# A change to a kernel

A Trainium2 kernel in Tile. Each change is traced through the code before it is run; then its result is given, and at the end why.

## The reference

~~~python
import numpy as np
import jax
import jax.numpy as jnp
def _softmax(x, axis=-1):
    return jax.nn.softmax(x, axis=axis)
def _gelu(x):
    return jax.nn.gelu(x, approximate=True)
def _silu(x):
    return jax.nn.silu(x)
def _sigmoid(x):
    return jax.nn.sigmoid(x)
def _layernorm(x, axis=-1, eps=1e-05):
    m = jnp.mean(x, axis=axis, keepdims=True)
    v = jnp.var(x, axis=axis, keepdims=True)
    return (x - m) / jnp.sqrt(v + eps)
def _scatter_add(tgt, idx, src, axis=0):
    return tgt.at[idx].add(src)
def _segment_sum(src, seg, n):
    return jax.ops.segment_sum(src, seg, n)
kernel_name = 'mk_gnn_preln_d1_gnn_r8_c1a144'
def setup_inputs(seed: int=0):
    np.random.seed(seed)
    _w = jnp.asarray
    def _rec_inputs():
        import jax
        import jax.numpy as jnp
        _gk = jax.random.key(seed)
        x = -0.0005121 + 1.001 * jax.random.normal(jax.random.fold_in(_gk, 1), (12500, 64), jnp.float32)
        _s = jax.random.randint(jax.random.fold_in(_gk, 2), (200000,), 0, 12500, jnp.int32)
        _d = jax.random.randint(jax.random.fold_in(_gk, 3), (200000,), 0, 12500, jnp.int32)
        _loop = jnp.arange(12500, dtype=jnp.int32)
        src = jnp.concatenate([_s, _d, _loop])
        dst = jnp.concatenate([_d, _s, _loop])
        _o = jnp.argsort(dst, stable=True)
        src = src[_o]
        dst = dst[_o]
        edge_attr_32 = -9.77346e-05 + 0.999888 * jax.random.normal(jax.random.fold_in(_gk, 12), (412500, 32), jnp.float32)
        return (x, src, dst, edge_attr_32)
    x, src, dst, edge_attr_32 = _rec_inputs()
    def _L0_gnn_setup():
        import jax, jax.numpy as jnp
        import numpy as np
        N_NODES = 6250
        N_EDGES = 200000
        NODE_DIM = 64
        EDGE_DIM = 32
        UNITS = 64
        def _glorot(key, shape):
            fan_in, fan_out = (shape[0], shape[1])
            lim = jnp.sqrt(6.0 / (fan_in + fan_out))
            return jax.random.uniform(key, shape, jnp.float32, -lim, lim)
        key = jax.random.key(seed)
        ks = jax.random.split(key, 16)
        msg_in = 2 * NODE_DIM + EDGE_DIM
        upd_in = NODE_DIM + UNITS
        return {'node_features': jax.random.normal(ks[0], (N_NODES, NODE_DIM), jnp.float32), 'edge_features': jax.random.normal(ks[1], (N_EDGES, EDGE_DIM), jnp.float32), 'senders': jax.random.randint(ks[2], (N_EDGES,), 0, N_NODES, jnp.int32), 'receivers': jnp.sort(jax.random.randint(ks[3], (N_EDGES,), 0, N_NODES, jnp.int32)), 'W1': _glorot(ks[4], (msg_in, UNITS)), 'b1': jnp.zeros((UNITS,), jnp.float32), 'W2': _glorot(ks[5], (UNITS, UNITS)), 'b2': jnp.zeros((UNITS,), jnp.float32), 'Wa1': _glorot(ks[6], (msg_in, UNITS)), 'ba1': jnp.zeros((UNITS,), jnp.float32), 'Wa2': _glorot(ks[7], (UNITS, 1)), 'ba2': jnp.zeros((1,), jnp.float32), 'Wu1': _glorot(ks[8], (upd_in, UNITS)), 'bu1': jnp.zeros((UNITS,), jnp.float32), 'Wu2': _glorot(ks[9], (UNITS, UNITS)), 'bu2': jnp.zeros((UNITS,), jnp.float32)}
    _L0_gnn_all = _L0_gnn_setup()
    _L0_gnn_in = {k: v for k, v in _L0_gnn_all.items() if k in ('W1', 'b1', 'W2', 'b2', 'Wa1', 'ba1', 'Wa2', 'ba2', 'Wu1', 'bu1', 'Wu2', 'bu2')}
    del _L0_gnn_all
    return {'x': x, 'src': src, 'dst': dst, 'edge_attr_32': edge_attr_32, 'L0_gnn_W1': _L0_gnn_in['W1'], 'L0_gnn_b1': _L0_gnn_in['b1'], 'L0_gnn_W2': _L0_gnn_in['W2'], 'L0_gnn_b2': _L0_gnn_in['b2'], 'L0_gnn_Wa1': _L0_gnn_in['Wa1'], 'L0_gnn_ba1': _L0_gnn_in['ba1'], 'L0_gnn_Wa2': _L0_gnn_in['Wa2'], 'L0_gnn_ba2': _L0_gnn_in['ba2'], 'L0_gnn_Wu1': _L0_gnn_in['Wu1'], 'L0_gnn_bu1': _L0_gnn_in['bu1'], 'L0_gnn_Wu2': _L0_gnn_in['Wu2'], 'L0_gnn_bu2': _L0_gnn_in['bu2']}
def reference(x, src, dst, edge_attr_32, L0_gnn_W1, L0_gnn_b1, L0_gnn_W2, L0_gnn_b2, L0_gnn_Wa1, L0_gnn_ba1, L0_gnn_Wa2, L0_gnn_ba2, L0_gnn_Wu1, L0_gnn_bu1, L0_gnn_Wu2, L0_gnn_bu2):
    import jax
    import jax.numpy as jnp
    def _L0_gnn_ref(node_features, edge_features, senders, receivers, W1, b1, W2, b2, Wa1, ba1, Wa2, ba2, Wu1, bu1, Wu2, bu2):
        import jax, jax.numpy as jnp
        import numpy as np
        N_NODES = 6250
        N_EDGES = 200000
        NODE_DIM = 64
        EDGE_DIM = 32
        UNITS = 64
        def _glorot(key, shape):
            fan_in, fan_out = (shape[0], shape[1])
            lim = jnp.sqrt(6.0 / (fan_in + fan_out))
            return jax.random.uniform(key, shape, jnp.float32, -lim, lim)
        act = jax.nn.swish
        msg_in = jnp.concatenate([node_features[senders], node_features[receivers], edge_features], axis=-1)
        messages = act(msg_in @ W1 + b1) @ W2 + b2
        att_logits = act(msg_in @ Wa1 + ba1) @ Wa2 + ba2
        att = jax.nn.softmax(att_logits, axis=0)
        messages = messages * att
        aggregated = jax.ops.segment_sum(messages, receivers, num_segments=node_features.shape[0])
        upd_in = jnp.concatenate([node_features, aggregated], axis=-1)
        return act(upd_in @ Wu1 + bu1) @ Wu2 + bu2
    h = jnp.maximum(_layernorm(x, axis=-1), 0.0)
    x = x + _L0_gnn_ref(h, edge_attr_32, src, dst, L0_gnn_W1, L0_gnn_b1, L0_gnn_W2, L0_gnn_b2, L0_gnn_Wa1, L0_gnn_ba1, L0_gnn_Wa2, L0_gnn_ba2, L0_gnn_Wu1, L0_gnn_bu1, L0_gnn_Wu2, L0_gnn_bu2)
    return x
~~~

## The kernel

This version passes the check below. Parts that the changes do not touch are left out, as marked.

~~~python
from contextlib import ExitStack
import concourse.bass as bass
import concourse.tile as tile
from concourse import bass_isa, mybir
from concourse._compat import with_exitstack
from concourse.masks import make_identity
F32 = mybir.dt.float32
I32 = mybir.dt.int32
AF = mybir.ActivationFunctionType
ALU = mybir.AluOpType
AX = mybir.AxisListType
ENG = mybir.EngineType
PSUM = bass.MemoryType.PSUM
DRAM = bass.MemoryType.DRAM
P = 128
EP = 128
D = 64
DE = 32
U = 64
C = 2 * U
S1 = U + 1
K = 8
G = 16
R = 32
SHIFT = 8
W = R + SHIFT
WR = 64
H = K // 2
E2 = H * EP
B = 4
NQ = 4
NC = 8
TABLES = 4
EVERY = 3
PHASE = 1
SLOTS = (((0, 24), (24, 24)), ((48, 24), (72, 12)), ((84, 24), (108, 20)))
ROUND = 12582912.0
WIDE = 128
EPS = 1e-5
NEG = -3.0e38
BIG = 3.0e38
PARTS = [("pair", 4 * C), ("we", C), ("bias", C), ("wu2h", 2 * D), ("wa2", U), ("bu2", D), ("w_bu", U),
         ("w2b", U), ("wu1a", U), ("wu2", D), ("ba2", 1), ("w_bup", 2 * U), ("bu1", 1)]
HALVED = 4
WHY = "a receiver's number; windows past the last node are padded"
@with_exitstack
def gnn_kernel(ctx: ExitStack, tc: tile.TileContext, n_edges, x, src, src_row, dst, dst_row, first, edge,
               weights, out):
    nc = tc.nc
    NB = x.shape[0] // P
    T = src.shape[1]
    NG = T // K
    NP = NB * P
    CB = 14 if NB % 14 == 0 else 2
    full = n_edges // EP
    const = ctx.enter_context(tc.tile_pool(name="const", bufs=1))
    dram = ctx.enter_context(tc.tile_pool(name="dram", bufs=1, space=DRAM))
    ts_d = dram.tile([NP, C], F32, name="ts_d")
    tr_d = dram.tile([NP + WR, C], F32, name="tr_d")
    hT_d = dram.tile([2 * D, NB // 2, P], F32, name="hT_d")
    bu_d = dram.tile([U, NB, P], F32, name="bu_d")
    NT = -(-NB // NC)
    bq_d = dram.tile([NT, P, P // 2 * NC], F32, name="bq_d")
    xb_d = dram.tile([NT, P, NC * D], F32, name="xb_d")
    ident = const.tile([P, P], F32, name="ident")
    make_identity(nc, ident)
    w_all = const.tile([P, sum(n for _, n in PARTS)], F32, name="w_all")
    part, at = {}, 0
    for name, n in PARTS:
        part[name] = w_all[:, at:at + n]
        at += n
    nh = sum(n for _, n in PARTS[:HALVED])
    w_pair = part["pair"].rearrange("p (r n) -> p r n", r=2)
# ... lines 74 to 79 left out
    src_full = const.tile([P, T], I32, name="src_sb")
    src_sb = src_full[:EP]
    base_sb = const.tile([1, NG + 1], I32, name="base_sb")
    iota_w = const.tile([P, 2, W], F32, name="iota_w")
    nc.gpsimd.iota(iota_w, pattern=[[-SHIFT, 2], [1, W]], base=0, channel_multiplier=0,
                   allow_small_or_imprecise_dtypes=True)
    iota_p = const.tile([P, 1], F32, name="iota_p")
# ... lines 87 to 89 left out
    real = const.tile([EP, K], F32, name="real")
# ... lines 91 to 93 left out
    unreal = const.tile([EP, K], F32, name="unreal")
    nc.vector.tensor_scalar(unreal, real, 1.0, BIG, op0=ALU.subtract, op1=ALU.mult)
    zero = const.tile([P, P], F32, name="zero")
    nc.vector.memset(zero, 0.0)
    dloc = const.tile([EP, T], F32, name="dloc")
    bj = const.tile([P, NG, 2], F32, name="bj")
    hT = const.tile([2 * D, NB // 2, P], F32, name="hT")
    far = const.tile([EP, 3], F32, name="far")
    wrong = const.tile([EP, 1], I32, name="wrong")
    gather = ctx.enter_context(tc.tile_pool(name="gather", bufs=7))
    with tc.tile_pool(name="node1", bufs=1) as node1, \
            tc.tile_pool(name="node", bufs=2) as node, \
            tc.tile_pool(name="node_ps", bufs=2, space=PSUM) as node_ps:
        x_v = x.rearrange("(p b) d -> p b d", b=NB)
        sizes = [8] + [min(CB, NB - 16 - c) for c in range(0, NB - 16, CB)] + [8] if NB > 16 else [NB]
        chunks = [(sum(sizes[:i]), n) for i, n in enumerate(sizes)]
        xcs = []
        for c, n in chunks:
            xc = node.tile([P, CB, D], F32, name="xc", bufs=min(len(chunks), 8))[:, :n, :]
            nc.sync.dma_start(xc, x_v[:, c:c + n, :])
            xcs.append(xc)
            if c == chunks[min(1, len(chunks) - 1)][0]:
                nc.sync.dma_start(w_all[:, :nh], weights[:, :nh])
                nc.sync.dma_start(w_all[:, nh:], weights[:, nh:])
        nc.sync.dma_start(src_full, src)
        nc.sync.dma_start(base_sb[:, :NG], first)
        dst_full = node1.tile([P, T], I32, name="dst_sb")
        nc.sync.dma_start(dst_full, dst)
        dst_sb = dst_full[:EP]
        base_full = node1.tile([P, NG], I32, name="base_p")
        base_p = base_full[:EP]
        nc.sync.dma_start(base_full, bass.AP(tensor=first.tensor, offset=first.offset,
                                             ap=[[0, P], [1, NG]]))
        pin = tc.keep_in_program_order
        def windows():
            pin(nc.vector.tensor_tensor(dloc.rearrange("p (g k) -> p g k", k=K),
                                        dst_sb.rearrange("p (g k) -> p g k", k=K),
                                        base_p[:, :, None].to_broadcast([EP, NG, K]), ALU.subtract))
            last4 = dloc.rearrange("p (g k) -> p g k", k=K)[:, :, H:]
            pin(nc.vector.tensor_scalar(last4, last4, -float(SHIFT), None, op0=ALU.add))
            pin(nc.vector.tensor_tensor(dloc[:, T - K:], dloc[:, T - K:], real, ALU.mult))
            for h in range(2):
                pin(nc.vector.tensor_scalar(bj[:, :, h], base_full, iota_p, float(SHIFT * h),
                                            op0=ALU.add, op1=ALU.add))
            fall = node1.tile([EP, NG - 1], F32, name="fall")
            pin(nc.vector.tensor_tensor(fall, base_p[:, :NG - 1], base_p[:, 1:], ALU.subtract))
            pin(nc.vector.tensor_reduce(far[:, 2:3], fall, AX.X, ALU.max))
        eps = node1.tile([P, 1], F32, name="eps")
        nc.vector.memset(eps, EPS)
        pin(nc.scalar.activation(node1.tile([P, 1], F32, name="spare"), eps, AF.Sqrt))
        xms, sqs, rstds, hs, tss = ({} for _ in range(5))
        def squares(i):
            subtract(i)
            square(i)
        def subtract(i):
            n = chunks[i][1]
            total = node.tile([P, CB], F32, name="total")[:, :n]
            pin(nc.vector.tensor_reduce(total, xcs[i], AX.X, ALU.add))
            xm = xms[i] = node.tile([P, CB, D], F32, name="xm", bufs=3)[:, :n, :]
            pin(nc.vector.scalar_tensor_tensor(xm, total[:, :, None].to_broadcast([P, n, D]), -1.0 / D,
                                               xcs[i], op0=ALU.mult, op1=ALU.add))
        def square(i):
            n = chunks[i][1]
            sq = sqs[i] = node.tile([P, CB, D], F32, name="sq", bufs=3)[:, :n, :]
            pin(nc.scalar.activation(sq, xms[i], AF.Square))
        def totals(i):
            n = chunks[i][1]
            rstd = rstds[i] = node.tile([P, CB], F32, name="rstd")[:, :n]
            pin(nc.vector.tensor_reduce(rstd, sqs.pop(i), AX.X, ALU.add))
        def deviation(i):
            pin(nc.scalar.activation(rstds[i], rstds[i], AF.Sqrt, bias=eps, scale=1.0 / D))
        def normal(i):
            n = chunks[i][1]
            rstd = rstds.pop(i)
            pin(nc.vector.reciprocal(rstd, rstd))
            h = hs[i] = node.tile([P, CB, D], F32, name="h")[:, :n, :]
            pin(nc.vector.scalar_tensor_tensor(h, xms.pop(i), 0.0,
                                               rstd[:, :, None].to_broadcast([P, n, D]),
                                               op0=ALU.max, op1=ALU.mult))
        def transpose(i):
            c, nn = chunks[i]
            h = hs.pop(i)
            pts = []
            for b in range(0, nn, 8):
                n = min(8, nn - b)
                pt = node_ps.tile([P, 4, P], F32, name="pt")
                for k in range(n // 2):
                    pin(nc.tensor.transpose(pt[:, k, :], h[:, b + 2 * k:b + 2 * k + 2, :], ident))
                q = (c + b) // 2
                pin(nc.scalar.copy(hT[:, q:q + n // 2, :], pt[:, :n // 2, :]))
        def senders(i, first, last):
            c, nn = chunks[i]
            last = min(last, nn)
            if first == 0:
                tss[i] = node.tile([P, CB, C], F32, name="ts")[:, :nn, :]
            ts = tss[i]
            for b in range(first, last, 4):
                m = min(4, last - b)
                pn = node_ps.tile([P, 4, C], F32, name="pn", bufs=4)
# ... lines 193 to 222 left out
        for c, nn in chunks:
            tr = node.tile([P, CB, C], F32, name="tr")[:, :nn, :]
            for b in range(0, nn, 4):
                n = min(4, nn - b)
                pn = node_ps.tile([P, 4, C], F32, name="pn", bufs=4)
# ... lines 228 to 240 left out
def node_bias(tc, b, v, work, ps):
    nc = tc.nc
    NB, w_bu = v["NB"], v["w_bu"]
    n = min(4, NB - b)
    hb = work.tile([D + 1, 4, P], F32, name="hb")
    nc.vector.memset(hb[D:, :, :], 1.0)
    for r in range(2):
        nc.sync.dma_start(hb[:D, r:n:2, :], v["hT_d"][r * D:(r + 1) * D, b // 2:(b + n) // 2, :])
    pb = ps.tile([P, 4, P], F32, name="mt")
    nc.tensor.matmul(pb[:U, :n, :], w_bu, hb[:, :n, :], start=True, stop=True)
    return pb[:U, :n, :]
def tile_bias(tc, c, first, v, work, ps, bus):
    nc = tc.nc
    pin = tc.keep_in_program_order
    m = min(NC, v["NB"] - c)
    if first:
        bus[c] = work.tile([U, P * NC], F32, name="bu", bufs=1)[:, :P * m]
    elif m <= 4:
        return
    i = 0 if first else 4
    n = min(4, m - i)
    pb = ps.tile([P, 4, P], F32, name="mt")[:, :n // 2, :]
    pin(nc.tensor.matmul(pb, v["w_bup"], v["hT"][:, (c + i) // 2:(c + i + n) // 2, :], start=True, stop=True))
    to = bus[c].rearrange("u (h k p b) -> u k h p b", h=2, k=2, b=m // 2)
    for b in range(i, i + n):
        r, k = b % 2, b // (m // 2)
        if b >= i + 2 and m // 2 > 1:
            continue
        q = 2 if m // 2 > 1 else 1
        rows = slice(r * U, (r + 1) * U)
        at = b - k * (m // 2)
        pin(nc.vector.tensor_scalar(
            to[:, k, :, :, at:at + 2 * q - 1:2],
            pb[rows, (b - i) // 2:(b - i) // 2 + q, :].rearrange("u q (h p) -> u h p q", h=2),
            v["bu1"][rows], None, op0=ALU.add))
def tile_bias_out(tc, c, v, bus):
    m = min(NC, v["NB"] - c)
    for h in range(2):
        tc.nc.sync.dma_start(v["bq_d"][c // NC, h * U:(h + 1) * U, :P // 2 * m],
                             bus[c][:, h * P // 2 * m:(h + 1) * P // 2 * m])
def halves(ap, c, n, k, NB):
    return ap.rearrange("(h p b) d -> p h b d", h=2, b=NB)[:, :, c + k * n // 2:c + (k + 1) * n // 2, :]
def tile_rest(tc, c, step, v, work, rest):
    nc = tc.nc
    n = min(NC, v["NB"] - c)
    if step == 0:
        xt = rest[c] = work.tile([P, 4 * P], F32, name="xt", bufs=1)[:, :n * D]
# ... lines 288 to 295 left out
    else:
        nc.sync.dma_start(v["xb_d"][c // NC, :, :n * D], rest.pop(c))
def one_pass(tc, n_edges, v):
    nc = tc.nc
    NB, T, NG, NP, NT = (v[k] for k in ("NB", "T", "NG", "NP", "NT"))
# ... lines 301 to 307 left out
    ACTS, WINS, AHEAD = 8, 3, 2
    starts = list(range(0, NG - 11, B)) + [NG - 11, NG - 9] + list(range(NG - 7, NG))
    NS = len(starts)
    batch = [sum(1 for i in starts if i <= g) - 1 for g in range(NG)]
    size = [e - i for i, e in zip(starts, starts[1:] + [NG])]
    pin = tc.keep_in_program_order
    with ExitStack() as ctx:
        keep = ctx.enter_context(tc.tile_pool(name="keep", bufs=1))
        NH = NP // 2
        sums = keep.tile([P, NH + 2 * W], F32, name="sums")
        stand = keep.tile([P, NH + 2 * W], F32, name="stand")
        bases = keep.tile([33, NG + 1], I32, name="bases")
        base_lo, base_hi = bases[0:1], bases[32:33]
        nc.vector.memset(base_lo, 0)
        nc.vector.memset(base_hi, 0)
        nc.vector.tensor_scalar(base_lo[:, :NG], base_sb[:, :NG], float(NH), float(W),
                                op0=ALU.min, op1=ALU.add)
        nc.vector.tensor_scalar(base_hi[:, :NG], base_sb[:, :NG], float(W - NH), 0.0,
                                op0=ALU.add, op1=ALU.max)
        nmax = keep.tile([P, NS + 1], F32, name="nmax")
        nc.vector.memset(nmax[:, 0:1], BIG)
        scale = keep.tile([P, NS], F32, name="scale")
        total = keep.tile([P, 1], F32, name="total")
        nc.vector.memset(total, 0.0)
        start = keep.tile([P, 2], F32, name="start")
        nc.vector.memset(start[:, 0:1], 0.0)
        nc.vector.memset(start[:, 1:2], BIG)
        ones = keep.tile([P, P], F32, name="ones")
        nc.vector.memset(ones, 1.0)
        inv = keep.tile([P, 1], F32, name="inv")
        eos = [keep.tile([P, NQ * H * P], F32, name=f"eo{i}") for i in range(2)]
        dbs = keep.tile([P, NQ * H * P], F32, name="dbs")
        hT = v["hT"].rearrange("d b p -> d (b p)")
        stack = keep.tile([2 * D, C], F32, name="stack")
        nc.vector.tensor_tensor(stack, v["w_pair"][:, 0, :C], v["w_pair"][:, 0, C:], ALU.add)
        half = keep.tile([P, 1], F32, name="half")
        nc.vector.memset(half[:D], 0.0)
        nc.vector.memset(half[D:], 1.0)
        w2u = keep.tile([S1, 2, U], F32, name="w2u")
        acts = [keep.tile([EP, K, S1], F32, name=f"acts{i}") for i in range(ACTS)]
        for a in acts:
            nc.vector.memset(a[:, :, U:S1], 1.0)
        wins = [keep.tile([P, 2, 2, C], F32, name=f"wins{i}") for i in range(WINS)]
# ... lines 351 to 355 left out
        with tc.tile_pool(name="work2", bufs=2) as work2, \
                tc.tile_pool(name="small", bufs=3) as small, \
                tc.tile_pool(name="pre_ps", bufs=AHEAD + 1, space=PSUM) as pre_ps, \
                tc.tile_pool(name="one_ps", bufs=1, space=PSUM) as one_ps:
            pes, gss, lgs, ps_, psums, sps, pps, ees, mts, nums, cols = ({} for _ in range(11))
            w2t_ps = one_ps.tile([P, 4, P], F32, name="mt")[:U, 0, :S1]
            nc.tensor.transpose(w2t_ps, w2b, ident[:S1, :S1])
            w2t = small.tile([U, S1], F32, name="w2t", bufs=1)
            nc.vector.tensor_copy(w2t, w2t_ps)
            w2u_ps = one_ps.tile([P, 4, P], F32, name="mt")[:S1, 0, :U]
            nc.tensor.matmul(w2u_ps, w2t, wu1a, start=True, stop=True)
            for h in range(2):
                nc.vector.tensor_copy(w2u[:, h, :], w2u_ps)
            chosen = {g for g in range(8, NG - 12) if g % EVERY == PHASE}
            def numbers(g):
                if g in chosen:
                    e = (g * K + K - 1) * EP
                    n = nums[g] = small.tile([P, EP], I32, name="num", bufs=2)
                    nc.sync.dma_start(n, bass.AP(tensor=v["src_row"].tensor,
                                                 offset=v["src_row"][:, e:].offset, ap=[[0, P], [1, EP]]))
            def places(g):
                if g not in chosen:
                    return
                n = nums[g]
                near = small.tile([1, EP], F32, name="near", bufs=1)
                to = small.tile([1, EP], I32, name="to", bufs=2)
                pin(nc.vector.tensor_scalar(to, n[0:1], 1, None, op0=ALU.logical_shift_right))
                m = NB // 2
                pin(nc.vector.tensor_scalar(near, to, 1.0 / m, 0.5 / m - 0.5, op0=ALU.mult, op1=ALU.add))
                pin(nc.vector.tensor_scalar(near, near, ROUND, None, op0=ALU.add))
                pin(nc.vector.tensor_scalar(near, near, ROUND, float(1 - m * P), op0=ALU.subtract, op1=ALU.mult))
                pin(nc.vector.scalar_tensor_tensor(to, to, float(P), near, op0=ALU.mult, op1=ALU.add))
                pin(nc.vector.tensor_scalar(n, n, 1, None, op0=ALU.bitwise_and))
                cols[g] = small.tile([P, EP], F32, name="cols", bufs=2), to
            def columns(g, first, n):
                if g not in chosen:
                    return
                to, at = cols[g]
                _, regs = nc.values_load_multi_w_load_instructions(
                    at[0:1, first:first + n], engines=[ENG.Activation], min_val=0, max_val=NP // 2 - 1,
                    skip_runtime_bounds_check_because=WHY)
                for i in range(n):
                    pin(nc.scalar.copy(to[:, first + i:first + i + 1], hT[:, bass.ds(regs[i], 1)]))
            def burst(g, k):
                for i in range(EVERY):
                    columns(g + 3 + i, *SLOTS[EVERY - 1 - i][k])
            at_sp, at_lo, at_hi, bus, rest = {}, {}, {}, {}, {}
            tr_w = bass.AP(tensor=tr_d.tensor, offset=tr_d.offset,
                           ap=[[C, NP + WR - SHIFT], [SHIFT * C, 2], [1, C]])
            def registers(g, engine, at, base=base_sb, top=NP - 1):
                n = min(NQ, NG + (base is not base_sb) - g)
                _, regs = nc.values_load_multi_w_load_instructions(
                    base[0:1, g:g + n], engines=[engine], min_val=0, max_val=top,
                    skip_runtime_bounds_check_because=WHY)
                for i in range(n):
                    at[g + i] = regs[i]
            def load(g):
                t = g * K
                if g % NQ == 0:
                    registers(g, ENG.SP, at_sp)
                full = gather.tile([P, K, C], F32, name="gs")
                gs = gss[g] = full[:EP]
                for j in range(K - (g in chosen)):
                    rows = WIDE if j in (2, 3) else EP
                    nc.gpsimd.indirect_dma_start(
                        out=full[:rows, j, :], out_offset=None, in_=ts_d[:, :],
                        in_offset=bass.IndirectOffsetOnAxis(ap=src_full[:rows, t + j:t + j + 1], axis=0))
                if g % NQ == 0:
                    n = min(NQ, NG - g) * E2
                    eo = eos[g // NQ % 2]
                    i = g // NQ % 2
                    db = dbs[i * WR:(i + 1) * WR].bitcast(I32)
                    for i in range(g, min(g + NQ, NG)):
                        e = slice((i - g) * E2, (i - g + 1) * E2)
                        ees[i] = eo[:, e], db[:, e]
                    nc.sync.dma_start(eo[WR:, :n],
                                      edge[:, g * E2:g * E2 + n])
                    for r in range(2):
                        nc.sync.dma_start(
                            db[r * R:(r + 1) * R, :n],
                            bass.AP(tensor=dst_row.tensor, offset=dst_row[r:r + 1, g * E2:].offset,
                                    ap=[[0, R], [1, n]]))
                eo, db = ees.pop(g)
                win = wins[g % WINS]
                for r in range(2):
                    nc.sync.dma_start(win[r * R:(r + 1) * R, :, r, :],
                                      tr_w[bass.ds(at_sp[g], R), :, :])
                for h in range(2):
                    e = slice(h * E2 // 2, (h + 1) * E2 // 2)
                    pin(nc.vector.tensor_scalar(eo[:WR, e], db[:, e], bj[g // NQ % 2 * WR:(g // NQ % 2 + 1) * WR, g, h:h + 1], None,
                                                op0=ALU.is_equal))
                pe = pes[g] = pre_ps.tile([P, K, C], F32, name="pe")[:EP]
                for q in range(H):
                    pin(nc.tensor.matmul(pe[:, 2 * q:2 * q + 2, :], eo[:, q * EP:(q + 1) * EP],
                                         win[:, q // 2, :, :], start=True,
                                         stop=q < H - 1 or g not in chosen))
                if g in chosen:
                    to, _ = cols[g]
                    pin(nc.vector.scalar_tensor_tensor(to, nums[g], half, to, op0=ALU.is_equal, op1=ALU.mult))
                    pin(nc.tensor.matmul(pe[:, K - 1, :], to, stack, start=False, stop=True))
            def begin(g):
                n = K - (g in chosen)
                pin(nc.vector.tensor_tensor(gss[g][:, :n, :], pes[g][:, :n, :], gss[g][:, :n, :], ALU.add))
                if n < K:
                    pin(nc.vector.tensor_copy(gss[g][:, n, :], pes[g][:, n, :]))
                pin(nc.scalar.activation(pes[g], gss[g], AF.Tanh))
            def end(g, then=None):
                s = batch[g]
                if g == starts[s]:
                    lgs[s] = small.tile([EP, B * K], F32, name="lg")
                gs, th = gss.pop(g), pes.pop(g)
                def message():
                    pin(nc.vector.scalar_tensor_tensor(acts[g % ACTS][:, :, 0:U], th[:, :, U:C], 1.0,
                                                       gs[:, :, U:C], op0=ALU.add, op1=ALU.mult))
                if g < NG - 1:
                    message()
                att = th[:, :, 0:U]
                pin(nc.vector.scalar_tensor_tensor(att, th[:, :, 0:U], 1.0, gs[:, :, 0:U],
                                                   op0=ALU.add, op1=ALU.mult))
                pin(nc.vector.tensor_tensor(att, att, wa2[:EP, None, :].to_broadcast([EP, K, U]),
                                            ALU.mult))
                k = (g - starts[s]) * K
                pin(nc.vector.tensor_reduce(lgs[s][:, k:k + K], att, AX.X, ALU.add))
# ... lines 479 to 484 left out
            def top(s):
                n = size[s] * K
                lg = lgs[s]
                pin(nc.vector.tensor_tensor(lg[:, :n], lg[:, :n], ba2_c[:EP].to_broadcast([EP, n]), ALU.add))
                if s == NS - 1:
                    pin(nc.vector.tensor_tensor(lg[:, n - K:n], lg[:, n - K:n], real, ALU.mult))
                    pin(nc.vector.tensor_tensor(lg[:, n - K:n], lg[:, n - K:n], unreal, ALU.add))
                mx = small.tile([EP, 1], F32, name="mx")
                pin(nc.vector.tensor_reduce(mx, lg[:, :n], AX.X, ALU.max))
                mt = one_ps.tile([P, 4, P], F32, name="mt")[:, 0, :EP]
                pin(nc.tensor.transpose(mt, mx.to_broadcast([EP, P]), ident[:EP, :EP]))
                return mt
            def weigh(s):
                n = size[s] * K
                gm = small.tile([P, 1], F32, name="gm")
                pin(nc.vector.tensor_reduce(gm, mts.pop(s), AX.X, ALU.max, negate=True))
                pin(nc.vector.tensor_tensor(nmax[:, s + 1:s + 2], gm, nmax[:, s:s + 1], ALU.min))
                fall = small.tile([P, 1], F32, name="fall")
                pin(nc.vector.tensor_tensor(fall, nmax[:, s + 1:s + 2], nmax[:, s:s + 1], ALU.subtract))
                pin(nc.scalar.activation(scale[:, s:s + 1], fall, AF.Exp))
                p = ps_[s] = small.tile([EP, B * K], F32, name="p")
                psum = small.tile([EP, 1], F32, name="psum")
                pin(nc.scalar.activation(p[:, :n], lgs.pop(s)[:, :n], AF.Exp, bias=nmax[:EP, s + 1:s + 2],
                                         accum_out=psum))
                psums[s] = psum
            def by_node(g):
                k = (g - starts[batch[g]]) * K
                wt = work2.tile([EP, K, W], F32, name="wt")
                p = ps_[batch[g]]
                for j in range(K):
                    pin(nc.vector.tensor_scalar(wt[:, j, :], iota_w[:EP, j // H, :],
                                                dloc[:, g * K + j:g * K + j + 1],
                                                p[:, k + j:k + j + 1],
                                                op0=ALU.is_equal, op1=ALU.mult))
                sp = sps[g] = one_ps.tile([P, 4, P], F32, name="sp")[:S1, 0, :W]
                for j in range(K):
                    pin(nc.tensor.matmul(sp, acts[g % ACTS][:, j, :], wt[:, j, :],
                                         start=j == 0, stop=j == K - 1))
            def out_of(g):
                sp = sps[g]
                ss = sps[g] = work2.tile([S1, W], F32, name="ss")
                pin(nc.scalar.copy(ss, sp))
            def project(g):
                pp = pps[g] = one_ps.tile([P, 4, P], F32, name="mt")[:, 0, :W]
                pin(nc.tensor.matmul(pp, w2u.rearrange("s h u -> s (h u)"), sps.pop(g),
                                     start=True, stop=True))
            def put(g, part=None):
# ... lines 532 to 535 left out
                for h, at in enumerate((at_lo, at_hi)):
                    rows, cols = slice(h * U, (h + 1) * U), bass.ds(at[g], W)
                    if part != "stand":
                        pp = pps[g]
                        if g == starts[s]:
                            pin(nc.vector.scalar_tensor_tensor(sums[rows, cols], sums[rows, cols],
                                                               scale[rows, s:s + 1], pp[rows],
                                                               op0=ALU.mult, op1=ALU.add))
                        else:
                            pin(nc.vector.tensor_tensor(sums[rows, cols], sums[rows, cols], pp[rows],
                                                        ALU.add))
                    if part != "sums":
                        pin(nc.vector.tensor_copy(stand[rows, cols],
                                                  nmax[rows, s + 1:s + 2].to_broadcast([U, W])))
            assert NB % 2 == 0 and NT <= 13
            bs, xs, spare = {}, {}, {}
            def width(t):
                return min(NC, NB - t * NC)
            def inputs(t):
                n = P // 2 * NC
                if t < 8:
                    i = (t // 4 + (NG - 1) // NQ + 1) % 2
                    bs[t], xs[t] = eos[i][:, t % 4 * n:(t % 4 + 1) * n], hT[:, t * n:(t + 1) * n]
                else:
                    gs = gather.tile([P, K, C], F32, name="gs").rearrange("p k c -> p (k c)")
                    bs[t], xs[t] = gs[:, :n], gs[:, n:]
                m = width(t)
                bs[t], xs[t] = bs[t][:, :P // 2 * m], xs[t][:, :m * D]
                nc.sync.dma_start(bs[t], bq_d[t, :, :P // 2 * m])
                nc.sync.dma_start(xs[t], xb_d[t, :, :m * D])
            at, weighed = [None, None], [0]
            def weigh_upto(s):
                while weighed[0] <= s:
                    weigh(weighed[0])
                    weighed[0] += 1
            def totals(s):
                pin(nc.vector.scalar_tensor_tensor(total[:EP], total[:EP], scale[:EP, s:s + 1], psums.pop(s),
                                                   op0=ALU.mult, op1=ALU.add))
            def sum_up(g):
                one, two = at
                if one is not None:
                    out_of(one)
                yield
                if two is not None:
                    put(two)
                yield
                if one is not None:
                    project(one)
                if g is not None:
                    s = batch[g]
                    weigh_upto(s)
                    if g == starts[s]:
                        totals(s)
                    by_node(g)
                at[:] = g, one
                yield
            for g in range(AHEAD):
                load(g)
            done = 0
            for g in range(NG):
# ... lines 596 to 604 left out
                if g < 4:
                    w = -(-(NH + 2 * W) // 4)
                    for k, table in enumerate((sums, stand)):
                        piece = table[:, g * w:min((g + 1) * w, NH + 2 * W)]
                        pin(nc.scalar.activation(
                            piece, start[:, k:k + 1].to_broadcast([P, piece.shape[1]]), AF.Copy))
                if more:
                    next(more)
                burst(g, 0)
                if g + AHEAD < NG:
                    load(g + AHEAD)
                numbers(g + 7)
                places(g + 6)
                if g >= 16 and g // 8 - 2 < NT and g % 8 in (1, 5):
                    tile_bias(tc, (g // 8 - 2) * NC, g % 8 == 1, v, work2, one_ps, bus)
                if more:
                    next(more)
                if g == NG - 1:
                    break
# ... lines 624 to 635 left out
                if 20 <= g < 27:
                    n = NB // 2 // 7
                    cut = slice((g - 20) * n, (g - 19) * n)
                    nc.sync.dma_start(v["hT_d"][:, cut, :], v["hT"][:, cut, :])
                if g == min(30, NG):
                    pin(nc.vector.tensor_reduce(far[:, 0:1], dloc, AX.X, ALU.max))
                    pin(nc.vector.tensor_scalar(far[:, 0:1], far[:, 0:1], -float(R - 1), None,
                                                op0=ALU.add))
                if g == min(40, NG):
                    pin(nc.vector.tensor_reduce(far[:, 1:2], dloc, AX.X, ALU.min, negate=True))
                if g == min(46, NG):
                    worst = small.tile([EP, 1], F32, name="worst", bufs=1)
                    pin(nc.vector.tensor_reduce(worst, far, AX.X, ALU.max))
                    worst_ps = one_ps.tile([P, 4, P], F32, name="mt")[:EP, 0, :EP]
                    pin(nc.tensor.transpose(worst_ps, worst.to_broadcast([EP, EP]), ident[:EP, :EP]))
                if g == min(47, NG):
                    pin(nc.vector.tensor_reduce(worst, worst_ps, AX.X, ALU.max))
                    pin(nc.vector.tensor_scalar(wrong, worst, 0.0, None, op0=ALU.is_gt))
# ... lines 654 to 659 left out
            tc.mark_branch_hint_location("again", "LikelyTaken",
                                         engines=[ENG.SP, ENG.DVE, ENG.PE, ENG.Activation])
            two, one = at[1], at[0]
            end(NG - 1, then=lambda: put(two))
            out_of(one)
# ... lines 665 to 672 left out
            free = [gather.tile([P, K, C], F32, name="gs").rearrange("p k c -> p (k c)") for _ in range(2)]
            free.append(hT[:, 8 * P // 2 * NC:8 * P // 2 * NC + K * C])
            uts, outs = ([f[:, i * P // 2 * NC:(i + 1) * P // 2 * NC] for f in free] for i in range(2))
            free_ps = [pre_ps.tile([P, K, C], F32, name="pe").rearrange("p k c -> p (k c)") for _ in range(3)]
# ... lines 677 to 679 left out
            def factor(t):
                n = width(t)
                if t in (1, 2):
                    acts_ps.append(one_ps.tile([P, 4, P], F32, name=(None, "sp", "mt")[t]).rearrange("p k c -> p (k c)"))
                fac = facs[t] = acts_ps[t % 3][:, :P // 2 * n]
                pin(nc.scalar.activation(fac.rearrange("u (p b) -> u p b", b=n),
                                         fv[:, :, t * NC:t * NC + n], AF.Exp, bias=last, scale=-1.0))
            def first(t):
                n = width(t)
                fac, ut = facs.pop(t), uts[t % 3][:, :P // 2 * n]
                for k in range(2):
                    pin(nc.vector.scalar_tensor_tensor(
                        ut.rearrange("u (k p i) -> u k p i", k=2, i=n // 2)[:, k],
                        sv[:, :, t * NC + k * n // 2:t * NC + (k + 1) * n // 2], inv,
                        fac.rearrange("u (p k i) -> u k p i", k=2, i=n // 2)[:, k],
                        op0=ALU.mult, op1=ALU.mult))
                pin(nc.gpsimd.tensor_tensor(ut, ut, bs.pop(t), ALU.add))
            def silu(t):
                n = P // 2 * width(t)
                ut, th = uts[t % 3][:, :n], acts_ps[t % 3][:, :n]
                pin(nc.scalar.activation(th, ut, AF.Tanh, scale=0.5))
                pin(nc.vector.scalar_tensor_tensor(ut, th, 1.0, ut, op0=ALU.add, op1=ALU.mult))
            def second(t):
                n = width(t) // 2
                uv = uts[t % 3][:, :P * n].rearrange("u (m i) -> u i m", i=n)
                po = pos[t] = free_ps[1 + t % 2][:, :H * 2 * D].rearrange("p (i h d) -> p i h d", h=2, d=D)[:, :n]
                for i in range(n):
                    pin(nc.tensor.matmul(po[:, i, :, :], uv[:, i], wu2h, start=True, stop=True))
            def rest(t):
                n = width(t)
                res = outs[t % 3][:, :n * D]
                rv, xv = (a.rearrange("p (h i d) -> p i h d", h=2, d=D) for a in (res, xs.pop(t)))
                pin(nc.vector.tensor_tensor(rv, pos.pop(t), xv, ALU.add))
                for k in range(2):
                    nc.sync.dma_start(
                        halves(v["out"], t * NC, n, k, NB),
                        res[k * P // 2:(k + 1) * P // 2].rearrange("p (h b d) -> p h b d", h=2, d=D))
            all_ps = one_ps.tile([P, 4, P], F32, name="mt")[:, 0, :]
# ... lines 718 to 735 left out
def general(tc, n_edges, v, dst):
    nc = tc.nc
    NB, T, NG, NP, CB, full = (v[k] for k in ("NB", "T", "NG", "NP", "CB", "full"))
    ident, src_sb, ts_d, tr_d, edge, dram = (
        v[k] for k in ("ident", "src_sb", "ts_d", "tr_d", "edge", "dram"))
    wa2, ba2_c, bu2_r, w2b, wu1a, wu2, bu_d, w_edge = (
        v[k] for k in ("wa2", "ba2_c", "bu2_r", "w2b", "wu1a", "wu2", "bu_d", "we"))
    with ExitStack() as ctx:
        keep = ctx.enter_context(tc.tile_pool(name="keep_g", bufs=1))
        act_d = dram.tile([EP, T, S1], F32, name="act_d")
        sum_d = [dram.tile([NP + P, S1], F32, name=f"sum_d{r}") for r in range(TABLES)]
        before = keep.tile([EP, EP], F32, name="before")
        nc.vector.memset(before, 1.0)
        nc.gpsimd.affine_select(before, before, pattern=[[-1, EP]], compare_op=ALU.is_gt, fill=0.0,
                                base=0, channel_multiplier=1)
        spare = keep.tile([EP, 1], F32, name="spare")
        nc.gpsimd.iota(spare, pattern=[[0, 1]], base=NP, channel_multiplier=1,
                       allow_small_or_imprecise_dtypes=True)
        dst_sb = keep.tile([EP, T], I32, name="dst_g")
        nc.sync.dma_start(dst_sb, dst)
        dstf = keep.tile([EP, T], F32, name="dstf")
        nc.vector.tensor_copy(dstf, dst_sb)
        logit = keep.tile([EP, T], F32, name="logit")
        zero = keep.tile([P, 9 * S1], F32, name="zero_g")
# ... lines 760 to 766 left out
        with tc.tile_pool(name="bu_g", bufs=2) as work, \
                tc.tile_pool(name="bu_g_ps", bufs=2, space=PSUM) as bu_ps:
            for b in range(0, NB, 4):
                n = min(4, NB - b)
                bu = work.tile([U, 4, P], F32, name="bu_g")[:, :n, :]
                nc.scalar.copy(bu, node_bias(tc, b, v, work, bu_ps))
                nc.sync.dma_start(bu_d[:, b:b + n, :], bu)
        with tc.tile_pool(name="gather_g", bufs=2) as gather, \
                tc.tile_pool(name="edge_g", bufs=2) as work, \
                tc.tile_pool(name="edge_g_ps", bufs=2, space=PSUM) as edge_ps:
            for g in range(0, T, G):
                ng = min(G, T - g)
                et = work.tile([DE, 2, G // 2 * EP], F32, name="et")
# ... lines 780 to 782 left out
                act = work.tile([EP, G, S1], F32, name="act")
                nc.vector.memset(act[:, :, U:S1], 1.0)
                for k in range(0, ng, K):
                    gs = gather.tile([EP, K, C], F32, name="gs_g")
                    gd = gather.tile([EP, K, C], F32, name="gd_g")
# ... lines 788 to 793 left out
                    pe = edge_ps.tile([P, K, C], F32, name="pe_g")[:EP]
# ... lines 795 to 801 left out
                    att = work.tile([EP, K, U], F32, name="att_g")
# ... lines 803 to 811 left out
        top = keep.tile([P, 1], F32, name="top")
        nc.vector.memset(top, NEG)
        nc.vector.tensor_reduce(top[:EP], logit, AX.X, ALU.max)
        top_all = keep.tile([P, 1], F32, name="top_all")
# ... lines 816 to 818 left out
        total = keep.tile([P, 1], F32, name="total_g")
        nc.vector.memset(total, 0.0)
        nc.vector.tensor_reduce(total[:EP], logit, AX.X, ALU.add)
        inv = keep.tile([P, 1], F32, name="inv_g")
        nc.gpsimd.partition_all_reduce(inv, total, P, bass_isa.ReduceOp.add)
        nc.vector.reciprocal(inv, inv)
        with tc.tile_pool(name="sums_g", bufs=2) as work, \
                tc.tile_pool(name="sums_g_ps", bufs=2, space=PSUM) as sums_ps:
            for g in range(0, T, G):
                ng = min(G, T - g)
                act = work.tile([EP, G, S1], F32, name="act")
                nc.sync.dma_start(act[:, :ng, :], act_d[:, g:g + ng, :])
                for k in range(0, ng, K):
                    t = g + k
                    mine = dstf[:, t:t + K]
                    row = sums_ps.tile([P, K, P], F32, name="row")[:EP, :, :EP]
# ... lines 835 to 837 left out
                    same = work.tile([EP, K, EP], F32, name="same")
                    nc.vector.tensor_tensor(same, row, mine[:, :, None].to_broadcast([EP, K, EP]), ALU.is_equal)
                    weight = work.tile([EP, K, EP], F32, name="weight")
# ... lines 841 to 843 left out
                    later = work.tile([EP, K], F32, name="later")
                    nc.vector.tensor_reduce(later, same, AX.X, ALU.max)
                    away = work.tile([EP, K], F32, name="away")
                    nc.vector.tensor_scalar(away, mine, -1.0, spare, op0=ALU.mult, op1=ALU.add)
                    nc.vector.tensor_tensor(away, away, later, ALU.mult)
                    to = work.tile([EP, K], I32, name="to")
                    nc.vector.tensor_tensor(to, away, mine, ALU.add)
                    ps = sums_ps.tile([P, K, P], F32, name="ps_g")[:EP]
# ... lines 852 to 854 left out
                    sm = work.tile([EP, K, S1], F32, name="sm")
# ... lines 856 to 864 left out
        with tc.tile_pool(name="upd_g", bufs=2) as work, \
                tc.tile_pool(name="upd_g_ps", bufs=2, space=PSUM) as upd_ps:
            for c in range(0, NB, CB):
                part = work.tile([P, TABLES, CB, S1], F32, name="part")
# ... lines 869 to 872 left out
                xc = work.tile([P, CB, D], F32, name="xc_g")
                nc.sync.dma_start(xc, x_v[:, c:c + CB, :])
                res = work.tile([P, CB, D], F32, name="res_g")
                for b in range(0, CB, 4):
                    n = min(4, CB - b)
                    pa = upd_ps.tile([S1, 4, P], F32, name="pa")
                    for i in range(n):
                        nc.tensor.transpose(pa[:, i, :], part[:, 0, b + i, :], ident)
                    sT = work.tile([S1, 4, P], F32, name="sT")
                    nc.vector.tensor_copy(sT[:, :n, :], pa[:, :n, :])
                    pg = upd_ps.tile([U, 4, P], F32, name="pg")
                    nc.tensor.matmul(pg[:, :n, :], w2b, sT[:, :n, :], start=True, stop=True)
                    aT = work.tile([U, 4, P], F32, name="aT")
                    nc.vector.tensor_scalar(aT[:, :n, :], pg[:, :n, :], inv[:U], None, op0=ALU.mult)
                    pu = upd_ps.tile([U, 4, P], F32, name="pu_g")
                    nc.tensor.matmul(pu[:, :n, :], wu1a, aT[:, :n, :], start=True, stop=True)
                    uT = work.tile([U, 4, P], F32, name="uT_g")
                    bb = work.tile([U, 4, P], F32, name="bb_g")
# ... lines 891 to 893 left out
                    po = upd_ps.tile([P, 4, D], F32, name="po_g")
# ... lines 895 to 900 left out
_WEIGHTS = ["W1", "b1", "W2", "b2", "Wa1", "ba1", "Wa2", "ba2", "Wu1", "bu1", "Wu2", "bu2"]
def _laid_out(w):
    import numpy as np
    first = np.concatenate([w["Wa1"], w["W1"]], axis=1)
# ... lines 905 to 920 left out
    part["bu1"][:, 0] = np.tile(w["bu1"], 2)
# ... lines 922 to 925 left out
def kernel(x, src, dst, edge_attr_32, **weights):
# ... lines 927 to 933 left out
    def padded(a, rows, mode="constant"):
        return np.pad(a, [(0, rows - a.shape[0])] + [(0, 0)] * (a.ndim - 1), mode=mode)
# ... lines 936 to 949 left out
    args = [nc.dram_tensor(k, v.shape, mybir.dt.from_np(v.dtype), kind="ExternalInput").ap()
            for k, v in arrays.items()]
    out = nc.dram_tensor("out_0_dram", (nb * P, D), F32, kind="ExternalOutput").ap()
# ... lines 953 to 957 left out
~~~

## The check

Each version is built for the chip and then run in the instruction-level simulator with its race detector on. The run must end, and the outputs must be finite and agree with the reference within bounds. A version can fail by a data race, a semaphore race, a deadlock, NaN or inf, wrong values, a read of memory that it has not written, or a refusal by the build. The simulator fills memory that was never written with NaN and refuses most reads of bytes that still belong to an earlier tile. Tile gives a tile its slot at its first write; tiles of one tag take their slots in the order in which the code first writes them, while other ready work may be reordered; a deadlock over slots is found when the kernel is built.

## Change 1, to the kernel above

~~~diff
--- before.py
+++ after.py
@@ -6,6 +6,7 @@
 from concourse.masks import make_identity
 F32 = mybir.dt.float32
 I32 = mybir.dt.int32
+U8 = mybir.dt.uint8
 AF = mybir.ActivationFunctionType
 ALU = mybir.AluOpType
 AX = mybir.AxisListType
@@ -31,9 +32,11 @@
 NQ = 4
 NC = 8
 TABLES = 4
-EVERY = 3
-PHASE = 1
-SLOTS = (((0, 24), (24, 24)), ((48, 24), (72, 12)), ((84, 24), (108, 20)))
+EVERY = 2
+PHASE = 0
+FIRST = 8
+SLOTS = (((0, 32), (32, 32)), ((64, 32), (96, 32)))
+HT_AT = 4224
 ROUND = 12582912.0
 WIDE = 128
 EPS = 1e-5
@@ -55,6 +58,7 @@
     full = n_edges // EP
     const = ctx.enter_context(tc.tile_pool(name="const", bufs=1))
     dram = ctx.enter_context(tc.tile_pool(name="dram", bufs=1, space=DRAM))
+    hT = const.tile([2 * D, NB // 2, P], F32, name="hT")
     ts_d = dram.tile([NP, C], F32, name="ts_d")
     tr_d = dram.tile([NP + WR, C], F32, name="tr_d")
     hT_d = dram.tile([2 * D, NB // 2, P], F32, name="hT_d")
@@ -97,7 +101,6 @@
     nc.vector.memset(zero, 0.0)
     dloc = const.tile([EP, T], F32, name="dloc")
     bj = const.tile([P, NG, 2], F32, name="bj")
-    hT = const.tile([2 * D, NB // 2, P], F32, name="hT")
     far = const.tile([EP, 3], F32, name="far")
     wrong = const.tile([EP, 1], I32, name="wrong")
     gather = ctx.enter_context(tc.tile_pool(name="gather", bufs=7))
@@ -366,36 +369,48 @@
             nc.tensor.matmul(w2u_ps, w2t, wu1a, start=True, stop=True)
             for h in range(2):
                 nc.vector.tensor_copy(w2u[:, h, :], w2u_ps)
-            chosen = {g for g in range(8, NG - 12) if g % EVERY == PHASE}
+            picks = [g for g in range(FIRST, NG - 12) if g % EVERY == PHASE]
+            chosen = {g: i for i, g in enumerate(picks)}
+            hT8 = v["hT"].rearrange("d b p -> d (b p)").bitcast(U8)
+            sets = [(i, min(P, len(picks) - i)) for i in range(0, len(picks), P)]
+            spots = keep.tile([P, len(sets), EP], I32, name="spots")
+            par_d = v["dram"].tile([len(sets) * P, EP], I32, name="par_d")
+            def places():
+                num, low, near = (small.tile([P, len(sets), EP], t, name=n, bufs=1)
+                                  for t, n in ((I32, "num"), (I32, "low"), (F32, "near")))
+                pin(nc.vector.memset(num, 0))
+                for k, (i, n) in enumerate(sets):
+                    e = (picks[i] * K + K - 1) * EP
+                    nc.sync.dma_start(num[:n, k, :], bass.AP(
+                        tensor=v["src_row"].tensor, offset=v["src_row"][:, e:].offset,
+                        ap=[[EVERY * K * EP, n], [1, EP]]))
+                m = NB // 2
+                pin(nc.vector.tensor_scalar(low, num, 1, None, op0=ALU.bitwise_and))
+                pin(nc.vector.tensor_scalar(num, num, 1, None, op0=ALU.logical_shift_right))
+                pin(nc.vector.tensor_scalar(near, num, 1.0 / m, 0.5 / m - 0.5, op0=ALU.mult, op1=ALU.add))
+                pin(nc.vector.tensor_scalar(near, near, ROUND, None, op0=ALU.add))
+                pin(nc.vector.tensor_scalar(near, near, ROUND, 4.0 * (1 - m * P), op0=ALU.subtract, op1=ALU.mult))
+                pin(nc.vector.tensor_scalar(near, near, float(HT_AT), None, op0=ALU.add))
+                pin(nc.vector.scalar_tensor_tensor(spots, num, 4.0 * P, near, op0=ALU.mult, op1=ALU.add))
+                for k, (i, n) in enumerate(sets):
+                    nc.sync.dma_start(par_d[k * P:k * P + n, :], low[:n, k, :])
+            places()
             def numbers(g):
                 if g in chosen:
-                    e = (g * K + K - 1) * EP
-                    n = nums[g] = small.tile([P, EP], I32, name="num", bufs=2)
-                    nc.sync.dma_start(n, bass.AP(tensor=v["src_row"].tensor,
-                                                 offset=v["src_row"][:, e:].offset, ap=[[0, P], [1, EP]]))
-            def places(g):
-                if g not in chosen:
-                    return
-                n = nums[g]
-                near = small.tile([1, EP], F32, name="near", bufs=1)
-                to = small.tile([1, EP], I32, name="to", bufs=2)
-                pin(nc.vector.tensor_scalar(to, n[0:1], 1, None, op0=ALU.logical_shift_right))
-                m = NB // 2
-                pin(nc.vector.tensor_scalar(near, to, 1.0 / m, 0.5 / m - 0.5, op0=ALU.mult, op1=ALU.add))
-                pin(nc.vector.tensor_scalar(near, near, ROUND, None, op0=ALU.add))
-                pin(nc.vector.tensor_scalar(near, near, ROUND, float(1 - m * P), op0=ALU.subtract, op1=ALU.mult))
-                pin(nc.vector.scalar_tensor_tensor(to, to, float(P), near, op0=ALU.mult, op1=ALU.add))
-                pin(nc.vector.tensor_scalar(n, n, 1, None, op0=ALU.bitwise_and))
-                cols[g] = small.tile([P, EP], F32, name="cols", bufs=2), to
+                    n = nums[g] = small.tile([P, EP], I32, name="half", bufs=3)
+                    row = par_d[chosen[g]:chosen[g] + 1, :]
+                    nc.sync.dma_start(n, bass.AP(tensor=row.tensor, offset=row.offset, ap=[[0, P], [1, EP]]))
+                    cols[g] = small.tile([P, EP], F32, name="cols", bufs=3)
             def columns(g, first, n):
                 if g not in chosen:
                     return
-                to, at = cols[g]
+                to, i = cols[g].bitcast(U8), chosen[g]
                 _, regs = nc.values_load_multi_w_load_instructions(
-                    at[0:1, first:first + n], engines=[ENG.Activation], min_val=0, max_val=NP // 2 - 1,
-                    skip_runtime_bounds_check_because=WHY)
+                    spots[i % P:i % P + 1, i // P, first:first + n], engines=[ENG.Activation],
+                    min_val=HT_AT, max_val=HT_AT + 2 * NP - 4, skip_runtime_bounds_check_because=WHY)
                 for i in range(n):
-                    pin(nc.scalar.copy(to[:, first + i:first + i + 1], hT[:, bass.ds(regs[i], 1)]))
+                    pin(nc.scalar.copy(to[:, 4 * (first + i):4 * (first + i) + 4],
+                                       hT8[:, bass.ds(regs[i] - HT_AT, 4)]))
             def burst(g, k):
                 for i in range(EVERY):
                     columns(g + 3 + i, *SLOTS[EVERY - 1 - i][k])
@@ -450,8 +465,8 @@
                                          win[:, q // 2, :, :], start=True,
                                          stop=q < H - 1 or g not in chosen))
                 if g in chosen:
-                    to, _ = cols[g]
-                    pin(nc.vector.scalar_tensor_tensor(to, nums[g], half, to, op0=ALU.is_equal, op1=ALU.mult))
+                    to = cols.pop(g)
+                    pin(nc.vector.scalar_tensor_tensor(to, nums.pop(g), half, to, op0=ALU.is_equal, op1=ALU.mult))
                     pin(nc.tensor.matmul(pe[:, K - 1, :], to, stack, start=False, stop=True))
             def begin(g):
                 n = K - (g in chosen)
@@ -613,8 +628,7 @@
                 burst(g, 0)
                 if g + AHEAD < NG:
                     load(g + AHEAD)
-                numbers(g + 7)
-                places(g + 6)
+                numbers(g + 6)
                 if g >= 16 and g // 8 - 2 < NT and g % 8 in (1, 5):
                     tile_bias(tc, (g // 8 - 2) * NC, g % 8 == 1, v, work2, one_ps, bus)
                 if more:
~~~

### Trace

1. The diff, hunk by hunk.
 - `U8` is added.
 - `EVERY` becomes 2, `PHASE` 0, `SLOTS` two rows of two 32-column pieces; `FIRST = 8` and `HT_AT = 4224` are new.
 - `hT` moves to the first tile of `const`, with shape and name unchanged.
 - The per-group `places(g)` becomes one `places()` over all chosen groups. New are `spots` (pool `keep`), `num`, `low`, `near` (pool `small`, bufs 1) and DRAM tile `par_d`.
 - `numbers` now loads a parity row into tag `half` and makes `cols`, both with 3 bufs.
 - `columns` loads registers from `spots` and copies 4 bytes through U8 views.
 - `load` pops `cols` and `nums`.
 - The loop calls `numbers(g + 6)` only.

2. Sizes. 12500 nodes give NB = 98, NP = 12544, m = 49. 412500 edges give 3223 blocks, so T = 3224 and NG = 403 (`kernel` is partly left out; these follow from the shapes). `picks` = 8, 10, ..., 390, which is 192 groups. `sets` = (0,128), (128,64). `spots` is [128, 2, 128] I32, 1024 bytes per partition. `par_d` has 256 rows, of which 0..191 are written.

3. Does the strided DMA fetch the right edges? Set 0 has e = (8·8+7)·128 and partition step EVERY·K·EP = 2048 elements, equal to two groups of 1024. Partition i is group 8+2i. Set 1 starts at picks[128] = 264, n = 64, and ends at group 390. The last element is 390·1024+896+127, inside the row. The unwritten half of `num` in set 1 is zero by `nc.vector.memset(num, 0)`, so the full-tile operations read written memory. The output `par_d[k*P:k*P+n]` takes only valid rows.

4. Arithmetic. For to = 49p+q, the float steps give near = round(to/49 + 0.5/49 - 0.5) = p: fractions run from -0.49 to +0.49, so rounding is safe. The result is 512·to + 4p(1-6272) + 4224 = 4(128q+p) + 4224. Largest terms: 512·6271 = 3,210,752 and 4·6271·127 = 3,185,668, both below 2^24, where the Trainium skill's VectorE page says fp32 is exact for integers. `low` is taken before `num` is shifted in place, both on VectorE through tracked tiles. p=127, q=48 gives 4·6271 = 25084, equal to `2 * NP - 4`. The slice then ends at byte 25088, the exact width of `hT8`.

5. Does a wrong `HT_AT` break it? The index is `regs[i] - HT_AT`, and `spots` contains +HT_AT. They cancel whatever address `hT` really gets. The constant can only help folding; it is not relied on for the value.

6. The U8 copy on ScalarE. Each byte 0..255 returns exactly, and 1-byte operands may start anywhere in SBUF. The narrow-write trouble concerns PSUM only; `cols` and `hT` are SBUF. Four bytes from offset 4c land at 4(first+i), so one fp32 column is rebuilt bit for bit. A byte is never NaN.

7. Coverage of `cols`. `burst(g, k)` calls `columns(g+3, *SLOTS[1][k])` and `columns(g+4, *SLOTS[0][k])`. Group 8: at g=4 slots (0,32),(32,32); at g=5 slots (64,32),(96,32). Together 128 columns. The second half-burst call stands in lines left out; since the old inner tuples also had two entries, k is 0 or 1. `load(8)` runs at g=6 after `burst(6,0)`, which serves groups 9 and 10. Group 200: bursts at 196 and 197, load at 198. Group 390: bursts at 386, 387, load at 388. `numbers(8)` comes at g=2, before the first burst at g=4. At 384 comes 390; later calls fall out of `chosen`.

8. Slots. Iteration g does `load(g+2)` and then `numbers(g+6)`. Live afterwards are g+4 and g+6, two of three. The fourth `half` or `cols` reuses the slot of group g, consumed at iteration g-2 by the compare and, for `cols`, by the TensorE matmul. First writes follow program order, and those readers are earlier than the new writer, so no cycle appears. The old tag order had two buffers; three is looser.

9. Is `par_d` read before it is written? The write is in `places()` on the sync queue, the read in `numbers`. Same-queue order alone does not order this read after that write per the Trainium skill's DMA page; the needed wait comes from the DRAM tile. The read is built with `row.tensor`, the same shape of access as `tr_w` on `tr_d`, so the tile is visible. Row `chosen[g]` is k·128 + partition, which matches. The name "dram" is in `v`, since `general` reads it.

10. Register loads. `spots[i % P:i % P + 1, i // P, ...]` starts at arbitrary partitions such as 5. Existing loads use partitions 0 and 32. This is a sequencer read of an address, not a lane operand; the Trainium skill does not state a restriction. 32 registers are loaded where 24 was the maximum. In each burst at most one of two groups is chosen, so 32 is the peak per call. The limit is not shown, and this stays a residual build risk.

11. Parity use. `nums.pop(g)` holds 0 or 1 in all 128 partitions via step 0. `half` in the compare is still the `keep` tile; the tag "half" in `small` is another pool. The comparison and `stack` matmul are as before, and `start=False` adds to the q=3 columns last written in that bank. No other matmul opens that bank between them.

12. Space. Added are 1024 (`spots`), 3072 (`num`, `low`, `near`) and 3072 (`half`, `cols`). Removed are 1024+1024+1024+512. The growth is 3584 bytes. Visible tiles in bytes: const about 62,900 (hT 25,088, src 12,896, dloc 12,896, weights 5,664, bj 3,232, rest); gather 28,672; keep about 102,400 (sums and stand 50,816, acts 16,640, eos 16,384, dbs 8,192, wins 6,144, rest); work2 about 9,000; small about 1,500 plus 7,168 plus `spots` 1,024. The sum is near 212,700, with some tiles in lines left out. Against 224 KiB less a 16 KiB ring (about 208 KiB) this would be tight. However, `HT_AT = 4224` for the first tile suggests a 4 KiB reservation in front, leaving about 225,000. The scratch setting is in unseen lines, so the total cannot be closed exactly.

13. The end phase. `inputs(t)` overwrites `hT` by DMA for t<8. The last `columns` reads are at g=387, and dynamic reads through `hT8` span the entire tile, so the write must wait for them. This rests on views of `v["hT"]` sharing the tile, as `rearrange` views already do.

14. Weighing. No value, coverage, slot or ordering fault was found. The riskiest new access is the U8 dynamic read of `hT8`, closed by `min_val=HT_AT, max_val=HT_AT + 2 * NP - 4` together with `regs[i] - HT_AT`. What remains is a build refusal over SBUF space or the 32 registers. The forecast is a pass.

Verdict before the run: it passes the check (chance of passing: 77 in 100).

### Result

The version passed the check. It also gave the right result on a Trainium2 chip.

## Why change 1 passed

A near version produced NaN or inf:

~~~text
NonfiniteError: cols_947 has 15 nan elements, 0.091552734375%
~~~

From that version to this one (the hunks that bear on the fault; 3 others are left out):

~~~diff
--- before.py
+++ after.py
@@ -32,7 +33,9 @@
 NC = 8
 TABLES = 4
-EVERY = 3
-PHASE = 1
-SLOTS = (((0, 24), (24, 24)), ((48, 24), (72, 12)), ((84, 24), (108, 20)))
+EVERY = 2
+PHASE = 0
+FIRST = 8
+SLOTS = (((0, 32), (32, 32)), ((64, 32), (96, 32)))
+HT_AT = 4224
 ROUND = 12582912.0
 WIDE = 128
@@ -367,35 +370,46 @@
             for h in range(2):
                 nc.vector.tensor_copy(w2u[:, h, :], w2u_ps)
-            chosen = {g for g in range(8, NG - 12) if g % EVERY == PHASE}
+            picks = [g for g in range(FIRST, NG - 12) if g % EVERY == PHASE]
+            chosen = {g: i for i, g in enumerate(picks)}
+            hT8 = v["hT"].rearrange("d b p -> d (b p)").bitcast(U8)
+            sets = [(i, min(P, len(picks) - i)) for i in range(0, len(picks), P)]
+            spots = keep.tile([P, len(sets), EP], I32, name="spots")
+            par_d = v["dram"].tile([len(sets) * P, EP], I32, name="par_d")
+            def places():
+                num, low, near = (small.tile([P, len(sets), EP], t, name=n, bufs=1)
+                                  for t, n in ((I32, "num"), (I32, "low"), (F32, "near")))
+                pin(nc.vector.memset(num, 0))
+                for k, (i, n) in enumerate(sets):
+                    e = (picks[i] * K + K - 1) * EP
+                    nc.sync.dma_start(num[:n, k, :], bass.AP(
+                        tensor=v["src_row"].tensor, offset=v["src_row"][:, e:].offset,
+                        ap=[[EVERY * K * EP, n], [1, EP]]))
+                m = NB // 2
+                pin(nc.vector.tensor_scalar(low, num, 1, None, op0=ALU.bitwise_and))
+                pin(nc.vector.tensor_scalar(num, num, 1, None, op0=ALU.logical_shift_right))
+                pin(nc.vector.tensor_scalar(near, num, 1.0 / m, 0.5 / m - 0.5, op0=ALU.mult, op1=ALU.add))
+                pin(nc.vector.tensor_scalar(near, near, ROUND, None, op0=ALU.add))
+                pin(nc.vector.tensor_scalar(near, near, ROUND, 4.0 * (1 - m * P), op0=ALU.subtract, op1=ALU.mult))
+                pin(nc.vector.tensor_scalar(near, near, float(HT_AT), None, op0=ALU.add))
+                pin(nc.vector.scalar_tensor_tensor(spots, num, 4.0 * P, near, op0=ALU.mult, op1=ALU.add))
+                for k, (i, n) in enumerate(sets):
+                    nc.sync.dma_start(par_d[k * P:k * P + n, :], low[:n, k, :])
+            places()
             def numbers(g):
                 if g in chosen:
-                    e = (g * K + K - 1) * EP
-                    n = nums[g] = small.tile([P, EP], I32, name="num", bufs=2)
-                    nc.sync.dma_start(n, bass.AP(tensor=v["src_row"].tensor,
-                                                 offset=v["src_row"][:, e:].offset, ap=[[0, P], [1, EP]]))
-            def places(g):
-                if g not in chosen:
-                    return
-                n = nums[g]
-                near = small.tile([1, EP], F32, name="near", bufs=1)
-                to = small.tile([1, EP], I32, name="to", bufs=2)
-                pin(nc.vector.tensor_scalar(to, n[0:1], 1, None, op0=ALU.logical_shift_right))
-                m = NB // 2
-                pin(nc.vector.tensor_scalar(near, to, 1.0 / m, 0.5 / m - 0.5, op0=ALU.mult, op1=ALU.add))
-                pin(nc.vector.tensor_scalar(near, near, ROUND, None, op0=ALU.add))
-                pin(nc.vector.tensor_scalar(near, near, ROUND, float(1 - m * P), op0=ALU.subtract, op1=ALU.mult))
-                pin(nc.vector.scalar_tensor_tensor(to, to, float(P), near, op0=ALU.mult, op1=ALU.add))
-                pin(nc.vector.tensor_scalar(n, n, 1, None, op0=ALU.bitwise_and))
-                cols[g] = small.tile([P, EP], F32, name="cols", bufs=2), to
+                    n = nums[g] = small.tile([P, EP], I32, name="half", bufs=3)
+                    row = par_d[chosen[g]:chosen[g] + 1, :]
+                    nc.sync.dma_start(n, bass.AP(tensor=row.tensor, offset=row.offset, ap=[[0, P], [1, EP]]))
+                    cols[g] = small.tile([P, EP], F32, name="cols", bufs=3)
             def columns(g, first, n):
                 if g not in chosen:
                     return
-                to, at = cols[g]
-                to8, hT8 = to.bitcast(mybir.dt.uint8), hT.bitcast(mybir.dt.uint8)
+                to, i = cols[g].bitcast(U8), chosen[g]
                 _, regs = nc.values_load_multi_w_load_instructions(
-                    at[0:1, first:first + n], engines=[ENG.Activation], min_val=0, max_val=NP // 2 - 1,
-                    skip_runtime_bounds_check_because=WHY)
+                    spots[i % P:i % P + 1, i // P, first:first + n], engines=[ENG.Activation],
+                    min_val=HT_AT, max_val=HT_AT + 2 * NP - 4, skip_runtime_bounds_check_because=WHY)
                 for i in range(n):
-                    pin(nc.scalar.copy(to8[:, 4 * (first + i):4 * (first + i + 1)], hT8[:, bass.ds(regs[i], 4)]))
+                    pin(nc.scalar.copy(to[:, 4 * (first + i):4 * (first + i) + 4],
+                                       hT8[:, bass.ds(regs[i] - HT_AT, 4)]))
             def burst(g, k):
                 for i in range(EVERY):
~~~

`columns` now moves each fp32 value of `hT` as four uint8 elements, so the easiest place to break it is the unit of the register offset. With m = 49, `places` computes 512·to − 4·6271·p + 4224 = 4(128q + p) + 4224. The read subtracts 4224 again in `bass.ds(regs[i] - HT_AT, 4)`. Every start is therefore a multiple of 4, and the largest, 25084, ends at byte 25088, the row's width. The destination `to[:, 4 * (first + i):4 * (first + i) + 4]` has the same scale, so one whole value is rebuilt bit for bit.

The near version also used byte views, but its `places` still produced the column number: `float(1 - m * P)` and `float(P)`, bounded by `NP // 2 - 1`. It read `hT8[:, bass.ds(regs[i], 4)]` at byte 128q + p. Unless that is a multiple of 4, the bytes of two neighbouring values are joined, and mantissa bytes can land in the exponent. The message fits: `cols_947 has 15 nan elements`, 15 of 128·128 = 16384 being its 0.091552734375%. Aligned starts would fetch a finite value from the wrong column. The rule, that an offset counts elements of the view's dtype, follows from the code and from the Trainium skill's SBUF page, where access-pattern offsets count elements.

The trace in hindsight. Step 4 decided it by deriving 4(128q + p) and the last byte; steps 5 and 6 closed the cancelled base and the byte copy. Step 12 is false in one item: "small about 1,500 plus 7,168 plus `spots` 1,024" counts `spots` twice, since 7,168 = 1,024 + 3,072 + 3,072 already holds it; its total near 212,700 is about 1,024 too high. The pass settles its space doubt and step 10's doubts about 32 registers and arbitrary start partitions. Step 5's purpose for `HT_AT` and step 12's 4 KiB reservation are guesses. Step 7 rested on the unseen second half-burst call, step 2 partly on the left-out lines of `kernel`.

To carry over. When a register-indexed copy is recast to a narrower dtype, recompute the register's value, its bounds, the slice length and the destination offset in elements of the new view.
